# A change to a kernel

A Trainium2 kernel in raw Bass. Each change is traced through the code before it is run; then its result is given, and at the end why.

## The inputs

From the reference program:

~~~python
kernel_name = 'mk_perceiver_d4_seqx_r4_ac1f24'
~~~

The reference program's inputs, by name, type and shape:

~~~text
x: float32 [16, 64, 256]
ctx_768: float32 [16, 1024, 192]
mask_BxS2_bk0: bool [16, 1024]
L0_xattn_Wq: float32 [256, 256]
L0_xattn_Wk: float32 [256, 192]
L0_xattn_Wv: float32 [256, 192]
L0_xattn_Wo: float32 [256, 256]
L0_attn_ln_w: float32 [256]
L0_attn_ln_b: float32 [256]
L0_attn_in_proj_w: float32 [1288, 256]
L0_attn_conv_w: float32 [768, 4]
L0_attn_conv_b: float32 [768]
L0_attn_dt_bias: float32 [8]
L0_attn_A_log: float32 [8]
L0_attn_D: float32 [8]
L0_attn_norm_w: float32 [512]
L0_attn_out_proj_w: float32 [256, 512]
L0_ffn_gate_w: float32 [8, 256]
L0_ffn_up_w: float32 [8, 256, 256]
L0_ffn_up_b: float32 [8, 256]
L0_ffn_down_w: float32 [8, 256, 256]
L0_ffn_down_b: float32 [8, 256]
L0_ffn_sh_up_w: float32 [256, 256]
L0_ffn_sh_up_b: float32 [256]
L0_ffn_sh_down_w: float32 [256, 256]
L0_ffn_sh_down_b: float32 [256]
L1_xattn_Wq: float32 [256, 512]
L1_xattn_Wk: float32 [192, 512]
L1_xattn_Wv: float32 [192, 512]
L1_xattn_Wo: float32 [512, 256]
L1_xattn_bo: float32 [256]
L1_attn_norm_w: float32 [256]
L1_attn_in_proj_w: float32 [1024, 256]
L1_attn_in_proj_b: float32 [1024]
L1_attn_conv_w: float32 [512, 512, 4]
L1_attn_conv_b: float32 [512]
L1_attn_out_proj_w: float32 [256, 512]
L1_attn_out_proj_b: float32 [256]
L1_attn_A_log: float32 [512, 16]
L1_attn_D_param: float32 [512]
L1_attn_dt: float32 [512]
L1_attn_B_param: float32 [512, 16]
L1_attn_C_param: float32 [512, 16]
L1_ffn_gate_w: float32 [8, 256]
L1_ffn_w1: float32 [8, 256, 1024]
L1_ffn_b1: float32 [8, 1024]
L1_ffn_w2: float32 [8, 1024, 256]
L1_ffn_b2: float32 [8, 256]
L2_xattn_Wq: float32 [256, 512]
L2_xattn_Wk: float32 [192, 512]
L2_xattn_Wv: float32 [192, 512]
L2_xattn_Wo: float32 [512, 256]
L2_xattn_bo: float32 [256]
L2_attn_in_proj_w: float32 [1024, 256]
L2_attn_conv_w: float32 [512, 1, 4]
L2_attn_conv_b: float32 [512]
L2_attn_x_proj_w: float32 [48, 512]
L2_attn_dt_proj_w: float32 [512, 16]
L2_attn_dt_proj_b: float32 [512]
L2_attn_A_log: float32 [512, 16]
L2_attn_D: float32 [512]
L2_attn_norm_w: float32 [512]
L2_attn_out_proj_w: float32 [256, 512]
L2_ffn_gate_w: float32 [8, 256]
L2_ffn_correction_bias: float32 [8]
L2_ffn_Wg: float32 [8, 256, 128]
L2_ffn_Wu: float32 [8, 256, 128]
L2_ffn_Wd: float32 [8, 128, 256]
L2_ffn_Wg_s: float32 [256, 128]
L2_ffn_Wu_s: float32 [256, 128]
L2_ffn_Wd_s: float32 [128, 256]
L3_xattn_ln_x_g: float32 [192]
L3_xattn_ln_x_b: float32 [192]
L3_xattn_ln_l_g: float32 [256]
L3_xattn_ln_l_b: float32 [256]
L3_xattn_qn_g: float32 [64]
L3_xattn_kn_g: float32 [64]
L3_xattn_Wq: float32 [256, 256]
L3_xattn_Wkv: float32 [512, 192]
L3_xattn_Wlkv: float32 [512, 256]
L3_xattn_Wo: float32 [256, 256]
L3_xattn_bo: float32 [256]
L3_attn_Wq: float32 [256, 256]
L3_attn_Wk: float32 [256, 256]
L3_attn_Wv: float32 [256, 256]
L3_attn_Wo: float32 [256, 256]
L3_ffn_wg: float32 [256, 8]
L3_ffn_w1: float32 [8, 256, 1024]
L3_ffn_b1: float32 [8, 1024]
L3_ffn_w2: float32 [8, 1024, 256]
L3_ffn_b2: float32 [8, 256]
~~~

## The kernel

This version passes the check below. Parts that the changes do not touch are left out, as marked.

~~~python
from contextlib import ExitStack, contextmanager
import numpy as np
import concourse.bass as bass
from concourse import mybir
ALU = mybir.AluOpType
ACT = mybir.ActivationFunctionType
AX = mybir.AxisListType
F32 = mybir.dt.float32
F32R = mybir.dt.float32r
P = 128
B, T, D = 16, 64, 256
N = B * T
S, DC = 1024, 192
CD = D // P
HALF = 512
SEMS = 40
class Core:
    def __init__(self, nc, dram, ctx):
        self.nc, self.dram = nc, dram
        sb = lambda name, shape: ctx.enter_context(nc.sbuf_tensor(name, shape, F32))
        self.sem_pool = [nc.alloc_semaphore(f"pool{i}") for i in range(SEMS)]
        self.xT = sb("xT", [P, CD, N])
        self.xn = sb("xn", [P, CD, N])
        self.ones = sb("ones", [P, P])
        self.ident = sb("ident", [P, P])
# ... lines 26 to 29 left out
    def stage(self, name, *signals):
        nc = self.nc
        self.count += 1
        tag = f"{name}{self.count}_"
        with ExitStack() as ctx:
            def sb(n, shape, dt=F32):
                return ctx.enter_context(nc.sbuf_tensor(tag + n, shape, dt))
            def ps(n, shape, dt=F32):
                return ctx.enter_context(nc.psum_tensor(tag + n, shape, dt))
            assert len(signals) <= SEMS
            yield (sb, ps, *self.sem_pool[:len(signals)])
        if signals:
            nums = [s.num for s in self.sem_pool[:len(signals)]]
            assert nums == list(range(nums[0], nums[0] + len(nums)))
            nc.all_engine_barrier(sems_to_clear=range(nums[0], nums[-1] + 1))
def load_constants(k):
    nc = k.nc
    with k.stage("load", "landed") as (sb, ps, landed):
        with nc.Block() as block:
            @block.sync
            def _(sp):
                sp.dma_start(k.xT[:], k.dram["xT"]).then_inc(landed, 16)
                sp.dma_start(k.ident[:], k.dram["ident"]).then_inc(landed, 16)
                sp.wait_ge(landed, 32)
            @block.vector
            def _(dve):
                dve.memset(k.ones[:], 1.0)
def store_result(k):
    nc = k.nc
    with k.stage("store", "stored") as (sb, ps, stored):
        with nc.Block() as block:
            @block.sync
            def _(sp):
                sp.dma_start(k.dram["outT"], k.xT[:]).then_inc(stored, 16)
# ... lines 64 to 79 stand in the diff
                if centre:
                    for n, c in items:
                        mm = pe.matmul(mean[:, bass.ts(n, HALF)], k.ones[:], src[:, c, bass.ts(n, HALF)],
# ... lines 83 to 94 stand in the diff
                    if centre:
# ... lines 96 to 105 stand in the diff
                    for n, c in items:
                        dve.wait_ge(mean_ready, n + 1)
# ... lines 108 to 130 stand in the diff
                    for q, (n, c) in enumerate(items):
                        dve.wait_ge(scaled, q + 1)
                        dve.tensor_scalar(dst[:, c, bass.ts(n, HALF)], dst[:, c, bass.ts(n, HALF)], w[:, c:c + 1],
                                          b[:, c:c + 1], ALU.mult, ALU.add)
def every_batch(eng, run):
    with eng.Fori(0, B // 2 - 1) as i:
        run(i * 2, 0, False)
        run(i * 2 + 1, 1, False)
    run(B - 2, 0, False)
    run(B - 1, 1, True)
def context_attention(k, name, heads, scale, bias):
    nc = k.nc
    slot = HALF // heads
    per = P // slot
    NC = HALF // P
    HQ = heads * T
    NJ = HQ // P
    NP = NJ // 2
    NK = S // P
    W = per * T
    KR = DC - P
    with ExitStack() as ctx:
# ... lines 153 to 159 left out
        with nc.sbuf_tensor(name + "_wq", [P, CD, HALF], F32) as wq:
# ... lines 161 to 163 left out
            layernorm(k, k.xT, k.xn, 1e-5)
            project(k, k.xn, wq, CD, NC, lambda act, m, n, bank: act.mul(qT[:, m, bass.ts(n, HALF)], bank, scale))
        with k.stage("att", "t_landed", "n_landed", "q_zero", "q_blocked", "step_t", "step_n", "t_split", "n_split",
                     "q_folded", "q_high", "q_low", "scored", "maxed", "exped", "inverted", "normed", "turned",
                     "probs_high", "probs_low", "mixed", "mix_taken", "projected", "proj_taken") as (
                sb, ps, t_landed, n_landed, q_zero, q_blocked, step_t, step_n, t_split, n_split, q_folded, q_high,
                q_low, scored, maxed, exped, inverted, normed, turned, probs_high, probs_low, mixed, mix_taken,
# ... lines 171 to 194 left out
            with nc.Block() as block:
# ... lines 196 to 213 left out
                def _(pool):
# ... lines 215 to 222 left out
                    def high(to, of):
                        return pool.tensor_tensor(to, of, over(k.ones[:, 0:to.shape[2]], 1, NK), ALU.mult)
# ... lines 225 to 255 left out
                def _(pe):
# ... lines 257 to 263 left out
                    def scores(b, s, j):
# ... lines 265 to 270 left out
                        for n in range(2):
                            to, at = sc[:, j % 2, bass.ts(n, HALF)], bass.ts(n, HALF)
                            pe.matmul(to, h0, cH[:, s, at], start=True, stop=False)
                            pe.matmul(to, h0, cL[:, s, at], start=False, stop=False)
                            pe.matmul(to, l0, cH[:, s, at], start=False, stop=False)
                            pe.matmul(to, h1, cR[:, s, at], start=False, stop=False)
                            mm = pe.matmul(to, l1, cR[:, s, at], start=False, stop=True)
                        mm.then_inc(scored, 1)
                    def turn(b, j):
# ... lines 280 to 284 left out
                        for n in range(NK):
                            mm = pe.transpose(tp[:, n, :], pr[:, j % 2, bass.ts(n, P)], k.ident[:])
                            if n % BANK == BANK - 1:
                                mm.then_inc(turned, 1)
                    def mix(b, s, p):
# ... lines 290 to 294 left out
                        for c in range(2):
                            to = av[:, p % 2, c, :]
                            passes = ((nH, pH), (nH, pL), (nL, pH)) if c == 0 else ((nR, pH), (nR, pL))
                            for n in range(NK):
                                for t, (of, w) in enumerate(passes):
# ... lines 300 to 373 left out
                def _(dve):
# ... lines 375 to 383 left out
                    def invert(b, j):
                        dve.wait_ge(exped, b * NJ + (j + 1))
                        dve.reciprocal(inv[:, j:j + 1], total[:, j:j + 1]).then_inc(inverted, 1)
                        dve.wait_ge(inverted, b * NJ + (j + 1))
# ... lines 388 to 417 left out
NT = N // P
# ... lines 419 to 429 left out
def over(ap, axis, n):
    ap = ap.unsqueeze(axis)
    shape = list(ap.shape)
    shape[axis] = n
    return ap.broadcast_to(shape)
def gate(k, name, combT, top, softmax, eps, factor=1.0, grouped=False, capacity=None):
    nc = k.nc
    comb_dram = k.comb
    with k.stage("gate", "landed", "logits_ready", "scores_in", "scores_out", "counted", "valued", "comb_ready",
# ... lines 439 to 459 left out
        ones = sb("ones", [P, 2 * NT])
# ... lines 461 to 464 left out
        with nc.Block() as block:
# ... lines 466 to 480 left out
            def _(pe):
                pe.wait_ge(landed, 64 + 16 * grouped)
                for t in range(NT):
                    for c in range(CD):
                        mm = pe.matmul(lg_ps[:, t, :], k.xn[:, c, bass.ts(t, P)], gw[:, c, :],
                                       start=c == 0, stop=c == CD - 1)
                mm.then_inc(logits_ready, 1)
                if capacity:
# ... lines 489 to 491 left out
                    pe.matmul(tot_ps[:].rearrange("p a e -> p (a e)"), k.ones[:], flat, start=True,
                              stop=True).then_inc(counted, 1)
                pe.wait_ge(comb_ready, 1)
                for t in range(NT):
                    mm = pe.transpose(ct_ps[0:E, bass.ts(t, P)], comb[:, t, :], k.ident[:])
# ... lines 497 to 506 left out
            def _(dve):
                link = Chain(dve, step)
                tt = dve.tensor_tensor
                def ranks(out, v, e, lower):
                    mine, other = over(v, 3, e), over(v, 2, e)
# ... lines 512 to 516 left out
                    link(tt(q, q, over(lw, 1, NT), ALU.mult))
# ... lines 518 to 520 left out
                if softmax:
                    dve.wait_ge(logits_ready, 1)
                    link(dve.tensor_reduce(row[:, 0, :], lg_ps[:], AX.X, ALU.max))
                    tt(lg[:], lg_ps[:], over(row[:, 0, :], 2, E), ALU.subtract).then_inc(scores_in, 1)
                    dve.wait_ge(scores_out, 1)
                    link(dve.tensor_reduce(row[:, 1, :], ex[:], AX.X, ALU.add))
                    link(dve.reciprocal(row[:, 2, :], row[:, 1, :]))
                    link(tt(pr[:], ex[:], over(row[:, 2, :], 2, E), ALU.mult))
                    choice = pr
                else:
                    dve.wait_ge(scores_out, 1)
                    link(tt(val[:], pr[:], over(bias[:], 1, NT), ALU.add))
# ... lines 533 to 536 left out
                    link(tt(pair, pair, over(grp[:, 2, :, :], 3, 2), ALU.mult))
                    choice = val
                ranks(rank[:], choice[:], E, tri[:])
                if capacity:
# ... lines 541 to 543 left out
                    link(dve.memset(ones[:], 1.0))
                    dve.wait_ge(counted, 1)
                    link(dve.tensor_copy(tot[:], tot_ps[:]))
                    for e in range(E):
                        ins = dve.tensor_tensor_scan(pre[:, :, e], ones[:], tot[:, :, e], 0.0, ALU.mult, ALU.add)
# ... lines 549 to 563 left out
                link(dve.tensor_scalar(row[:, 0, :], row[:, 0, :], eps, 1.0 / factor, ALU.add, ALU.mult))
                link(dve.reciprocal(row[:, 1, :], row[:, 0, :]))
# ... lines 566 to 568 left out
                tt(comb[:], lg[:], over(row[:, 1, :], 2, E), ALU.mult).then_inc(comb_ready, 1)
# ... lines 570 to 572 left out
def split_weights(pool, k, ready, done, parts, raw):
    ones = k.ones[:]
    for (high, low), x in zip(parts, raw):
        tiles = lambda ap: ap.rearrange("p c (j q) -> p (c j) q", q=P)
        n = x.shape[1] * x.shape[2] // P
        pool.tensor_tensor(tiles(high), tiles(x), over(ones, 1, n), ALU.mult).then_inc(ready, 1)
# ... lines 579 to 582 left out
def experts(k, name, hidden, func, gated, up_bias, down_bias, shared, gate_args):
# ... lines 584 to 588 left out
    R = 4
    LAG = 2 + gated
    LAST = E if shared else E - 1
    with ExitStack() as ctx:
# ... lines 593 to 604 left out
        layernorm(k, k.xT, k.xn, 1e-5)
        gate(k, name, combT, **gate_args)
        with k.stage("moe", "w0_landed", "w1_landed", "c0_landed", "c1_landed", "high_ready", "split_ready",
                     "x_high", "x_low", "up_done", "activated", "weighed", "high_taken", "scaled", "down_done",
                     "closed", "gated_in") as (
                sb, ps, w0_landed, w1_landed, c0_landed, c1_landed, high_ready, split_ready, x_high, x_low,
                up_done, activated, weighed, high_taken, scaled, down_done, closed, gated_in):
# ... lines 612 to 625 left out
            with nc.Block() as block:
# ... lines 627 to 676 left out
                def _(pe):
                    for u in range(4):
                        pe.matmul(y_ps[:, u, :], k.ident[:], k.xT[:, u // 2, bass.ts(u % 2, HALF)],
# ... lines 680 to 685 left out
                    def up(first, q, s, j):
                        pe.wait_ge(weighed, first + (q + 1))
                        at, half = bass.ts(j // 2, P), bass.ts(j % 2, HALF)
                        for g in range(UP):
                            for c in range(CD):
                                mm = product(up_ps[:, q % RP, g, :], wuH[:, s, g * CD + c, at],
                                             wuL[:, s, g * CD + c, at], xH[:, c, half], xL[:, c, half],
                                             c == 0, c == CD - 1)
                        mm.then_inc(up_done, 1)
                    def down(first, q, s, j, last):
                        pe.wait_ge(scaled, first + (q + 1))
# ... lines 697 to 701 left out
                    def run(items, first, arrive, last=False):
                        for q in range(len(items) + LAG):
                            if q < len(items):
                                s, j = items[q]
# ... lines 706 to 708 left out
                            if q >= LAG:
                                down(first, q - LAG, *items[q - LAG], last)
# ... lines 711 to 721 left out
                def _(act):
                    act.copy(xH[:, 0, :], k.xn[:, 0, :]).then_inc(x_high, 1)
                    act.copy(xH[:, 1, :], k.xn[:, 1, :]).then_inc(x_high, 1)
                    def run(items, first, arrive):
                        for q in range(len(items) + 1):
                            if q < len(items):
                                s, j = items[q]
# ... lines 729 to 746 left out
                    for u in range(4):
                        x = k.xT[:, u // 2, bass.ts(u % 2, HALF)]
# ... lines 749 to 753 left out
                def _(dve):
                    dve.sem_inc(weighed, RP)
                    for c in range(CD):
                        dve.wait_ge(x_high, c + 1)
                        dve.tensor_tensor(xL[:, c, :], k.xn[:, c, :], xH[:, c, :].bitcast(F32), ALU.subtract
                                          ).then_inc(x_low, 1)
                    def run(items, first, weighted):
                        for q in range(len(items) + 1):
                            if q < len(items):
                                s, j = items[q]
# ... lines 764 to 778 left out
                            if q >= 1:
                                at = (q - 1) % R
                                dve.wait_ge(high_taken, first + q)
                                dve.tensor_tensor(hsL[:, at, :], hs[:, at, :], hsH[:, at, :].bitcast(F32),
                                                  ALU.subtract).then_inc(scaled, 1)
# ... lines 784 to 795 left out
def project(k, src, weights, chunks_in, tiles, drain):
    nc = k.nc
    RING = 4
    items = [(m, n) for m in range(tiles) for n in range(2)]
    with k.stage("proj", "ready", "taken") as (sb, ps, ready, taken):
        bank = ps("bank", [P, RING, HALF])
        with nc.Block() as block:
            @block.tensor
            def _(pe):
                pe.wait_ge(k.weights, k.due)
                for q, (m, n) in enumerate(items):
# ... lines 807 to 813 left out
            def _(act):
                act.wait_ge(k.weights, k.due)
                for q, (m, n) in enumerate(items):
                    act.wait_ge(ready, q + 1)
                    drain(act, m, n, bank[:, q % RING, :]).then_inc(taken, 1)
def add_projection(k, src, weights, chunks_in, more=None, bias=None):
    nc = k.nc
    with k.stage("out", "summed", "added") as (sb, ps, summed, added):
        y_ps = ps("y_ps", [P, 4, HALF])
        with nc.Block() as block:
# ... lines 824 to 833 left out
            def _(dve):
                dve.wait_ge(k.weights, k.due)
                for c in range(CD):
                    if more is not None:
                        dve.tensor_tensor(k.xT[:, c, :], k.xT[:, c, :], more[:, c, :], ALU.add).then_inc(added, 1)
                for u in range(CD * 2):
                    m, n = u // 2, u % 2
                    x = k.xT[:, m, bass.ts(n, HALF)]
# ... lines 842 to 848 left out
def causal_conv(k, raw, out, w, b, chunks_in):
    nc = k.nc
    with k.stage("conv", "tapped", "convolved") as (sb, ps, tapped, convolved):
# ... lines 852 to 858 left out
                                      ALU.mult, ALU.add).then_inc(tapped, 1)
                for s in range(1, 4):
                    for c in range(chunks_in):
                        a, r = by_batch(acc[:, c, :]), by_batch(raw[:, c, :])
                        dve.wait_ge(tapped, (s - 1) * chunks_in + c + 1)
                        dve.scalar_tensor_tensor(a[:, :, s:], r[:, :, 0:T - s], w[:, c, 3 - s:4 - s], a[:, :, s:],
                                                 ALU.mult, ALU.add).then_inc(tapped, 1)
            @block.scalar
            def _(act):
                for c in range(chunks_in):
                    act.wait_ge(tapped, 3 * chunks_in + c + 1)
                    act.activation(out[:, c, :], acc[:, c, :], ACT.Silu)
def multiply(k, out, a, b, chunks_in):
    nc = k.nc
    with nc.Block() as block:
        @block.vector
        def _(dve):
            for c in range(chunks_in):
                dve.tensor_tensor(out[:, c, :], a[:, c, :], b[:, c, :], ALU.mult)
def state_space_duality(k):
    nc = k.nc
    H, DI = 8, 512
    IC = DI // P
    layernorm_src = k.xT
    with ExitStack() as ctx:
        keep = lambda n, shape: ctx.enter_context(nc.sbuf_tensor(f"ssd_{n}", shape, F32))
        win = keep("win", [P, CD, 11 * P])
        wout = keep("wout", [P, IC, D])
        cw = keep("cw", [P, 6, 4])
        cb = keep("cb", [P, 6])
        dcol = keep("dcol", [P, IC])
        nw = keep("nw", [P, IC])
        ln = keep("ln", [P, 2, CD])
        dtb = keep("dtb", [H, 2])
        sel = keep("sel", [H, H, P])
        bar = keep("bar", [P, P])
        fresh = keep("fresh", [H, N])
        u = keep("u", [P, CD, N])
        zs = keep("zs", [P, IC, N])
        y = keep("y", [P, IC, N])
        dt = keep("dt", [H, 2, N])
        xc = keep("xc", [P, 6, N])
        d = k.dram
        prefetch(k, (ln[:], d["L0_attn_ln"]), (win[:], d["L0_attn_in"]), (wout[:], d["L0_attn_out"]),
                 (cw[:], d["L0_attn_cw"]), (cb[:], d["L0_attn_cb"]), (dcol[:], d["L0_attn_D"]),
                 (nw[:], d["L0_attn_nw"]), (dtb[:], d["L0_attn_dt"]), (sel[:], d["pick8"]), (bar[:], d["bar"]),
                 (fresh[:], d["fresh"].partition_broadcast(H)))
        layernorm(k, layernorm_src, k.xn, 1e-5)
        layernorm(k, k.xn, u, 1e-5, affine=(ln[:, 0, :], ln[:, 1, :]))
        with nc.sbuf_tensor("ssd_raw", [P, 6, N], F32) as raw:
            def drain(act, m, n, bank):
                if m < IC:
                    return act.activation(zs[:, m, bass.ts(n, HALF)], bank, ACT.Silu)
                if m < IC + 6:
                    return act.copy(raw[:, m - IC, bass.ts(n, HALF)], bank)
                return act.activation(dt[:, 0, bass.ts(n, HALF)], bank[0:H, :], ACT.Identity, bias=dtb[:, 0:1])
            project(k, u, win, CD, 11, drain)
            causal_conv(k, raw, xc, cw, cb, 6)
        softplus(k, dt[:, 0:1], 1, rows=H)
        with k.stage("dt", "a_ready", "step") as (sb, ps, a_ready, step):
            t2 = sb("t2", [H, N])
            na = sb("na", [H, 1])
            with nc.Block() as block:
                @block.scalar
                def _(act):
                    act.activation(na[:], dtb[:, 1:2], ACT.Exp).then_inc(a_ready, 1)
                @block.vector
                def _(dve):
                    link = Chain(dve, step)
                    dve.wait_ge(a_ready, 1)
                    link(dve.tensor_scalar(t2[:], dt[:, 0, :], na[:, 0:1], -1.0, ALU.mult, ALU.mult))
                    dve.tensor_tensor_scan(dt[:, 1, :], fresh[:], t2[:], 0.0, ALU.mult, ALU.add)
        with k.stage("ssd", "tile_in", "grams", "cums", "cols_ready", "x_turned", "cols_taken", "diffed", "masked",
# ... lines 932 to 943 left out
            with nc.Block() as block:
# ... lines 945 to 956 left out
                def _(pe):
                    def before(t, s):
                        pe.wait_ge(tile_in, t * 2 + 2)
                        pe.matmul(g_ps[:, s, 0:P], xin[:, s, IC, :], xin[:, s, IC + 1, :], start=True, stop=True)
                        pe.transpose(g_ps[:, s, P:P + H], din[:, s, 1, :], k.ident[0:H, 0:H])
                        pe.transpose(g_ps[:, s, P + H:P + 2 * H], din[:, s, 0, :],
                                     k.ident[0:H, 0:H]).then_inc(cols_ready, 1)
# ... lines 964 to 967 left out
                        for c in range(IC):
                            mm = pe.transpose(x_ps[:, s, bass.ts(c, P)], xin[:, s, c, :], k.ident[:])
# ... lines 970 to 990 left out
                def _(dve):
                    dve.sem_inc(diffed, 1)
                    def before(t, s):
# ... lines 994 to 997 left out
                        dve.tensor_tensor(dec[:, s], c_ps[:], over(cols[:, s, 0:H], 2, P),
                                          ALU.subtract).then_inc(diffed, 1)
                        dve.wait_ge(x_turned, t + 1)
                        dve.tensor_tensor(xdt[:, s, :].rearrange("p (h q) -> p h q", h=H),
                                          x_ps[:, s, :].rearrange("p (h q) -> p h q", h=H),
                                          over(cols[:, s, H:2 * H], 2, 64), ALU.mult).then_inc(x_scaled, 1)
                        dve.wait_ge(diffed, t + 2)
                        dve.tensor_tensor(dec[:, s], dec[:, s], over(bar[:], 1, H), ALU.add).then_inc(masked, 1)
                    def after(t, s):
                        dve.wait_ge(decayed, t + 1)
                        dve.tensor_tensor(dec[:, s], dec[:, s], over(g_ps[:, s, 0:P], 1, H),
# ... lines 1009 to 1020 left out
        layernorm(k, y, y, 1e-5, affine=(nw, None), centre=False, width=IC)
        add_projection(k, y, wout, IC, more=k.xn)
def long_convolution(k):
# ... lines 1024 to 1027 left out
    with ExitStack() as ctx:
# ... lines 1029 to 1049 left out
        layernorm(k, k.xT, k.xn, 1e-5)
        with k.stage("kern", "act_in", "act_out", "step") as (sb, ps, act_in, act_out, step):
# ... lines 1052 to 1056 left out
            with nc.Block() as block:
# ... lines 1058 to 1068 left out
                def _(dve):
# ... lines 1070 to 1073 left out
                    tt(x[:], a[:], over(sg[:], 2, NS), ALU.mult).then_inc(act_in, 1)
                    dve.wait_ge(act_in, 1)
                    for c in range(IC):
                        ins = tt(e[:, c], over(x[:, c], 1, T), over(iota[:], 2, NS), ALU.mult)
# ... lines 1078 to 1083 left out
                    link(dve.reciprocal(a[:], x[:]))
# ... lines 1085 to 1087 left out
                    for c in range(IC):
                        dve.wait_ge(act_out, 3 + c)
                        link(tt(e[:, c], e[:, c], over(th[:, c], 1, T), ALU.mult))
                        link(dve.tensor_reduce(kern[:, c, :], e[:, c], AX.X, ALU.add))
                    dve.tensor_tensor(kern[:, :, 0:1], kern[:, :, 0:1], over(dts[:, 1], 2, 1), ALU.add)
        with nc.sbuf_tensor("lc_pad", [P, IC, B * (T + PAD)], F32) as pad:
            padded = pad[:].rearrange("p c (b t) -> p c b t", t=T + PAD)
            with nc.sbuf_tensor("lc_u", [P, CD, N], F32) as u:
# ... lines 1096 to 1099 left out
                layernorm(k, k.xn, u, 1e-6, affine=(nw, None), centre=False)
# ... lines 1101 to 1106 left out
            with k.stage("fullconv", "ready", "taken", "lagged", "diag_ready", "diag_used") as (
                    sb, ps, ready, taken, lagged, diag_ready, diag_used):
                RING = 4
                bank = ps("bank", [P, 4, HALF])
                last = ps("last", [P, 2, HALF])
                diag = sb("diag", [P, RING, P])
                items = [(m, n) for m in range(IC) for n in range(2)]
                halves = lambda ap, n: by_batch(ap[:, bass.ts(n, HALF)])
                with nc.Block() as block:
                    @block.tensor
                    def _(pe):
                        for q, (m, n) in enumerate(items):
# ... lines 1119 to 1126 left out
                        pe.wait_ge(taken, len(items))
                        for lag in range(T):
                            pe.wait_ge(diag_ready, lag + 1)
                            for n in range(2):
                                x, to = halves(xs[:, IC - 1, :], n), by_batch(last[:, n, :])
                                mm = pe.matmul(to[:, :, lag:], diag[:, lag % RING, :], x[:, :, 0:T - lag],
# ... lines 1133 to 1135 left out
                    def _(act):
                        for q, (m, n) in enumerate(items):
# ... lines 1138 to 1140 left out
                        for lag in range(T):
                            if lag >= RING:
                                act.wait_ge(diag_used, lag - RING + 1)
                            act.activation(diag[:, lag % RING, :], k.ident[:], ACT.Identity,
                                           scale=kern[:, IC - 1, lag:lag + 1]).then_inc(diag_ready, 1)
# ... lines 1146 to 1164 left out
        add_projection(k, y, wout, IC, more=k.xn, bias=outb)
def softplus(k, v, parts, rows=P):
    nc = k.nc
    with k.stage("softplus", "absed", "exped", "shifted", "logged", "topped", "lost") as (
            sb, ps, absed, exped, shifted, logged, topped, lost):
        e = sb("e", [rows, parts, N])
        w = sb("w", [rows, parts, N])
        with nc.Block() as block:
# ... lines 1173 to 1181 left out
            def _(dve):
# ... lines 1183 to 1191 left out
                for c in range(parts):
                    dve.wait_ge(exped, c + 1)
                    dve.wait_ge(topped, parts + c + 1)
                    dve.tensor_scalar(w[:, c, :], e[:, c, :], 1.0, None, ALU.add).then_inc(shifted, 1)
                for c in range(parts):
                    dve.wait_ge(shifted, c + 1)
                    dve.scalar_tensor_tensor(e[:, c, :], w[:, c, :], -1.0, e[:, c, :], ALU.add,
                                             ALU.subtract).then_inc(lost, 1)
                for c in range(parts):
                    dve.wait_ge(lost, c + 1)
                    dve.tensor_tensor(v[:, c, :], v[:, c, :], e[:, c, :], ALU.subtract).then_inc(shifted, 1)
                for c in range(parts):
                    dve.wait_ge(logged, c + 1)
                    dve.wait_ge(shifted, parts + c + 1)
                    dve.tensor_tensor(v[:, c, :], v[:, c, :], w[:, c, :], ALU.add)
def selective_scan(k):
# ... lines 1208 to 1212 left out
    with ExitStack() as ctx:
# ... lines 1214 to 1221 left out
        with ExitStack() as early:
# ... lines 1223 to 1234 left out
            layernorm(k, k.xT, k.xn, 1e-5)
# ... lines 1236 to 1239 left out
            project(k, k.xn, win, CD, 2 * IC, drain)
            causal_conv(k, raw, xc, cw, cb, IC)
            project(k, xc, wx, IC, 1, lambda act, m, n, bank: act.copy(xd[:, 0, bass.ts(n, HALF)], bank[0:3 * NS, :]))
            with k.stage("bc", "stored") as (sb, ps, stored):
# ... lines 1244 to 1257 left out
        with k.stage("scan", "rows_landed", "a_ready", "in_taken", "decay_out", "decay_ready", "drive_ready",
# ... lines 1259 to 1261 left out
            RING = 4
# ... lines 1263 to 1272 left out
            with nc.Block() as block:
# ... lines 1274 to 1352 left out
                def _(pe):
                    for g in range(2):
                        with pe.Fori(0, IC) as c:
                            it = c + g * IC
                            for n in range(NS):
# ... lines 1358 to 1360 left out
                                pe.matmul(y_ps[:], k.ident[:], hc[:, n % RING, :], start=n == 0,
                                          stop=n == NS - 1).then_inc(summed, 1)
        with k.stage("skip", "skipped") as (sb, ps, skipped):
# ... lines 1364 to 1372 left out
        layernorm(k, y, y, 1e-8, affine=(nw, None), centre=False, width=IC)
        add_projection(k, y, wout, IC)
def correlation_attention(k):
# ... lines 1376 to 1379 left out
    with ExitStack() as ctx:
# ... lines 1381 to 1388 left out
        layernorm(k, k.xT, k.xn, 1e-5)
        with k.stage("centre", "step") as (sb, ps, step):
            mean = sb("mean", [P, CD * 2 * heads])
            with nc.Block() as block:
                @block.vector
                def _(dve):
# ... lines 1395 to 1399 left out
                    dve.tensor_tensor(w, w, over(mean[:], 2, dk), ALU.subtract)
        with k.stage("qk", "ready", "squared", "var_ready", "copied", "added") as (
                sb, ps, ready, squared, var_ready, copied, added):
            sq = sb("sq", [P, 2, HALF])
            bank = ps("bank", [P, 2, HALF])
            vbank = ps("vbank", [P, 2, HALF])
            items = [(m, n) for m in range(2 * IC) for n in range(2)]
            with nc.Block() as block:
                @block.tensor
                def _(pe):
                    for q in range(len(items) + 1):
                        if q < len(items):
                            m, n = items[q]
                            if q >= 2:
                                pe.wait_ge(squared, q - 1)
                            for c in range(CD):
                                mm = pe.matmul(bank[:, q % 2, :], wqk[:, c, bass.ts(m, P)],
                                               k.xn[:, c, bass.ts(n, HALF)], start=c == 0, stop=c == CD - 1)
                            mm.then_inc(ready, 1)
                        if q >= 1:
                            if q >= 3:
                                pe.wait_ge(added, q - 2)
                            pe.wait_ge(squared, q)
                            pe.matmul(vbank[:, (q - 1) % 2, :], vmat[:], sq[:, (q - 1) % 2, :], start=True,
                                      stop=True).then_inc(var_ready, 1)
                @block.scalar
                def _(act):
                    for q, (m, n) in enumerate(items):
                        act.wait_ge(ready, q + 1)
                        act.copy(qk[:, m, bass.ts(n, HALF)], bank[:, q % 2, :]).then_inc(copied, 1)
                        if q >= 2:
                            act.wait_ge(var_ready, q - 1)
                        act.activation(sq[:, q % 2, :], bank[:, q % 2, :], ACT.Square).then_inc(squared, 1)
                @block.vector
                def _(dve):
                    for q, (m, n) in enumerate(items):
                        x = qk[:, m, bass.ts(n, HALF)]
                        dve.wait_ge(copied, q + 1)
                        dve.wait_ge(var_ready, q + 1)
                        dve.tensor_tensor(x, x, vbank[:, q % 2, :], ALU.add).then_inc(added, 1)
        with k.stage("corr", "zeroed", "batch_in", "v_ready", "v_taken", "scored", "shifted", "exped", "normed",
                     "turned", "turned_v", "mixed", "out_taken", "step") as (
                sb, ps, zeroed, batch_in, v_ready, v_taken, scored, shifted, exped, normed, turned, turned_v,
# ... lines 1443 to 1454 left out
            with nc.Block() as block:
                @block.gpsimd
                def _(pool):
# ... lines 1458 to 1460 left out
                    def take(b, s):
                        if not (isinstance(b, int) and b == 0):
                            pool.wait_ge(batch_in, b * (per + 1))
                        pool.tensor_copy(xb[:, s], over(k.xn[:, :, bass.ds(b * T, T)], 2, 2)).then_inc(batch_in, 1)
# ... lines 1465 to 1476 left out
                def _(pe):
# ... lines 1478 to 1488 left out
                    def turn(b, s):
                        pe.wait_ge(normed, b + 1)
                        for m in range(IC):
                            mm = pe.transpose(t_ps[:, m, :], sm[:, s, 2 * m:2 * m + 2, :].rearrange(
                                "p a t -> p (a t)"), k.ident[:])
# ... lines 1494 to 1512 left out
                def _(act):
                    act.sem_inc(v_taken, 1)
                    act.sem_inc(out_taken, 1)
                    def before(b, s):
                        act.wait_ge(v_ready, b + 1)
                        act.copy(vb[:, s, :], v_ps[:]).then_inc(v_taken, 1)
                        act.wait_ge(shifted, b + 1)
# ... lines 1520 to 1531 left out
                def _(dve):
                    def shift(b, s):
# ... lines 1534 to 1536 left out
                        dve.tensor_tensor(sm[:, s], s_ps[:, s], over(row[:, s, 0, :], 2, T),
                                          ALU.subtract).then_inc(shifted, 1)
                    def norm(b, s):
# ... lines 1540 to 1542 left out
                        dve.reciprocal(row[:, s, 2, :], row[:, s, 1, :]).then_inc(step, 1)
                        dve.wait_ge(step, b * 3 + 3)
                        dve.tensor_tensor(sm[:, s], sm[:, s], over(row[:, s, 2, :], 2, T),
# ... lines 1546 to 1557 left out
def masked_cross_attention(k):
# ... lines 1559 to 1561 left out
    NK = S // P
# ... lines 1563 to 1565 left out
    with ExitStack() as ctx:
# ... lines 1567 to 1587 left out
        layernorm(k, k.xT, k.xn, 1e-5)
        layernorm(k, k.xn, lat, 1e-5, affine=(lnl[:, 0, :], lnl[:, 1, :]))
        with k.stage("fold", "spread", "bias_ready", "scaled", "sums_ready", "centred", "split", "step",
                     "cleared", "cast") as (
                sb, ps, spread, bias_ready, scaled, sums_ready, centred, split, step, cleared, cast):
# ... lines 1593 to 1596 left out
            with nc.Block() as block:
                @block.tensor
                def _(pe):
                    pe.wait_ge(spread, 2)
# ... lines 1601 to 1603 left out
                    pe.wait_ge(scaled, 3)
                    for c in range(2):
                        mm = pe.matmul(s_ps[:], k.ones[:], wc[:, c, :], start=c == 0, stop=c == 1)
# ... lines 1607 to 1611 left out
                def _(dve):
                    dve.wait_ge(k.weights, k.due)
                    for c in range(2):
                        dve.tensor_scalar(bB[:, c, :], k.ones[:], lnx[:, 1, c:c + 1], None, ALU.mult
                                          ).then_inc(spread, 1)
# ... lines 1617 to 1621 left out
                    for c in range(3):
                        dve.tensor_scalar(wc[:, c, :], wc[:, c, :], lnx[:, 0, c:c + 1], None, ALU.mult
                                          ).then_inc(scaled, 1)
                    dve.tensor_copy(bkb[:], b_ps[:, 0:IC * P])
                    dve.wait_ge(sums_ready, 1)
                    dve.wait_ge(scaled, 3)
                    for c, rows in ((0, P), (1, KR), (2, P)):
                        dve.scalar_tensor_tensor(wc[0:rows, c, :], s_ps[0:rows, :], -1.0 / DC, wc[0:rows, c, :],
                                                 ALU.mult, ALU.add).then_inc(centred, 1)
                    dve.wait_ge(centred, 3)
# ... lines 1632 to 1644 left out
        with k.stage("qnorm", "squared", "summed", "shifted", "rooted", "step") as (
                sb, ps, squared, summed, shifted, rooted, step):
            sq = sb("sq", [P, IC, N])
            n_ps = ps("n_ps", [P, IC, N])
            with nc.Block() as block:
                @block.scalar
                def _(act):
                    act.activation(sq[:], qT[:], ACT.Square).then_inc(squared, 1)
                    act.wait_ge(summed, 1)
                    act.activation(sq[:], n_ps[:], ACT.Sqrt, scale=1.0 / dk).then_inc(rooted, 1)
                @block.tensor
                def _(pe):
                    pe.wait_ge(squared, 1)
                    for c in range(IC):
                        for n in range(2):
                            mm = pe.matmul(n_ps[:, c, bass.ts(n, HALF)], pair[:], sq[:, c, bass.ts(n, HALF)],
# ... lines 1661 to 1663 left out
                def _(dve):
                    link = Chain(dve, step)
                    dve.wait_ge(rooted, 1)
                    link(dve.tensor_scalar(sq[:], sq[:], 1e-8, None, ALU.max))
                    link(dve.reciprocal(sq[:], sq[:]))
                    dve.scalar_tensor_tensor(qT[:], qT[:], qg[:, 0:1], sq[:], ALU.mult, ALU.mult)
        attend_masked(k, wl, wkH, wkL, wv, bkb, bars, lat, qT, oT)
        add_projection(k, oT, wo, IC, bias=bo)
def attend_masked(k, wl, wkH, wkL, wv, bkb, bars, lat, qT, oT):
# ... lines 1673 to 1675 left out
    KW = IC * P
    NK = S // P
# ... lines 1678 to 1680 left out
    KUSES = G + 1
# ... lines 1682 to 1684 left out
    with k.stage("mx", "t_landed", "n_landed", "set_up", "batch_in", "split_step",
                 "split_ready", "xs_ready", "var_ready", "var_rooted", "rs_ready", "kproj", "kp_taken", "squared",
                 "sums_ready", "sums_rooted", "keys_ready", "turned", "taken0", "taken1", "scored",
                 "maxed", "exped", "inverted", "mixed", "normed", "mix_turned", "mix_taken", "projected",
                 "out_taken", "step") as (
            sb, ps, t_landed, n_landed, set_up, batch_in, split_step, split_ready,
            xs_ready, var_ready, var_rooted, rs_ready, kproj, kp_taken, squared, sums_ready, sums_rooted,
            keys_ready, turned, taken0, taken1, scored, maxed, exped, inverted, mixed, normed,
# ... lines 1693 to 1707 left out
        sq = sb("sq", [P, NK + 1, KW])
# ... lines 1709 to 1732 left out
        with nc.Block() as block:
# ... lines 1734 to 1755 left out
            def _(pool):
# ... lines 1757 to 1764 left out
                def take(b, s):
                    pool.tensor_copy(lb[:, s], lat[:, :, bass.ds(b * T, T)]).then_inc(batch_in, 1)
                    pool.tensor_copy(pick[:, s, :], k.ident[:, bass.ds(b, 1)].broadcast_to([P, P])).then_inc(batch_in, 1)
# ... lines 1768 to 1773 left out
                def scale(b, s):
                    pool.wait_ge(rs_ready, b + 1)
                    pool.tensor_tensor(xs[:, s, :, 0:DC], land[:], over(rs[:, s, :], 2, DC), ALU.mult
# ... lines 1777 to 1806 left out
            def _(pe):
# ... lines 1808 to 1811 left out
                def project_keys(i, s, g):
# ... lines 1813 to 1819 left out
                    if g < G:
                        for t in range(2):
                            at, bank = bass.ts(2 * g + t, P), to[:, bass.ts(t, KW)]
# ... lines 1823 to 1872 left out
                def turn_mix(i, s, c):
                    pe.wait_ge(normed, (i * 2 + s) * IC + (c + 1))
                    pe.transpose(av[:, 2 * P:3 * P], mix[:, 0:P], k.ident[:])
                    pe.transpose(av[0:KR + 1, 3 * P:4 * P], mix[:, P:DC + 1], k.ident[:]).then_inc(mix_turned, 1)
# ... lines 1877 to 1935 left out
            def _(act):
# ... lines 1937 to 1943 left out
                def square(i, s, part):
# ... lines 1945 to 1947 left out
                    act.activation(sq[:, j, :], kv[:, j, :], ACT.Square).then_inc(squared, 1)
                def root_var(i, s):
                    act.wait_ge(var_ready, i * 2 + (s + 1))
                    act.activation(mv[:, :, 1], mv[:, :, 1], ACT.Sqrt).then_inc(var_rooted, 1)
                def root_sums(i, s):
                    act.wait_ge(sums_ready, (i * 2 + s) * 2 + 2)
                    act.activation(rn[:], rn[:], ACT.Sqrt, scale=1.0 / dk).then_inc(sums_rooted, 1)
# ... lines 1955 to 1999 left out
            def _(dve):
# ... lines 2001 to 2008 left out
                def variance(link):
# ... lines 2010 to 2015 left out
                    dve.tensor_tensor(mv[:, :, 1], mv[:, :, 1], mv[:, :, 0], ALU.add).then_inc(var_ready, 1)
                def invert_std(i, s):
                    dve.wait_ge(var_rooted, i * 2 + (s + 1))
                    dve.reciprocal(rs[:, s, :], mv[:, :, 1]).then_inc(rs_ready, 1)
                def take_keys(i, s, g):
# ... lines 2021 to 2024 left out
                    at = kp[:, (s * KUSES + g) % 2, :]
# ... lines 2026 to 2034 left out
                def sums(i, s, part):
                    dve.wait_ge(squared, (i * 2 + s) * 2 + (part + 1))
# ... lines 2037 to 2039 left out
                def norm_keys(i, s, link):
# ... lines 2041 to 2044 left out
                    dve.tensor_tensor(keys, keys, over(rn[:], 3, dk), ALU.mult).then_inc(keys_ready, 1)
# ... lines 2046 to 2050 left out
                def scale_latents(i, s, c):
                    b = i * 2 + s
                    dve.wait_ge(exped, b * IC + (c + 1))
                    dve.reciprocal(col[:, 2, c:c + 1], col[:, 1, c:c + 1]).then_inc(inverted, 1)
                    dve.wait_ge(inverted, b * (2 * IC) + (2 * c + 1))
                    dve.tensor_scalar(sm[:, c, S:KEYS], sm[:, c, S:KEYS], col[:, 2, c:c + 1], None, ALU.mult
                                      ).then_inc(inverted, 1)
# ... lines 2058 to 2158 left out
    both = lambda g, u: np.concatenate([chunks(g), chunks(u)], 1)
# ... lines 2160 to 2254 left out
~~~

## The check

Each version is built for the chip and then run in the instruction-level simulator with its race detector on. The run must end, and the outputs must be finite and agree with the reference within bounds. A version can fail by a data race, a semaphore race, a deadlock, NaN or inf, wrong values, a read of memory that it has not written, or a refusal by the build. The simulator fills memory that was never written with NaN and refuses most reads of bytes that still belong to an earlier tile.

## Change 1, to the kernel above

~~~diff
--- before.py
+++ after.py
@@ -64,16 +64,20 @@
                 sp.wait_ge(stored, 16)
 def layernorm(k, src, dst, eps, affine=None, centre=True, width=CD):
     nc = k.nc
-    with k.stage("ln", "mean_ready", "centred", "squared", "var_ready", "shifted", "rooted",
-                 "inverted", "scaled") as (
-            sb, ps, mean_ready, centred, squared, var_ready, shifted, rooted, inverted, scaled):
+    TH = HALF // P
+    with k.stage("ln", "mean_ready", "centred", "squared", "var_ready", "shifted", "rooted", "inverted",
+                 "diag_ready", "spread_ready", "scaled") as (
+            sb, ps, mean_ready, centred, squared, var_ready, shifted, rooted, inverted, diag_ready,
+            spread_ready, scaled):
         mean = ps("mean", [P, N])
-        var = ps("var", [P, N])
+        var = ps("var", [P, 2, TH])
+        spread = ps("spread", [P, N])
         sq = sb("sq", [P, width, N])
-        rstd = sb("rstd", [P, N])
+        rstd = sb("rstd", [P, 2, TH])
+        diag = sb("diag", [P, 2, TH, P])
         cen = sb("cen", [P, width, N]) if centre else None
         x = cen if centre else src
-        items = [(n, c) for n in range(N // HALF) for c in range(width)]
+        items = [(n, c) for n in range(2) for c in range(width)]
         with nc.Block() as block:
             @block.tensor
             def _(pe):
@@ -83,12 +87,17 @@
                                        start=c == 0, stop=c == width - 1)
                         if c == width - 1:
                             mm.then_inc(mean_ready, 1)
-                for q, (n, c) in enumerate(items):
-                    pe.wait_ge(squared, q + 1)
-                    mm = pe.matmul(var[:, bass.ts(n, HALF)], k.ones[:], sq[:, c, bass.ts(n, HALF)],
-                                   start=c == 0, stop=c == width - 1)
-                    if c == width - 1:
-                        mm.then_inc(var_ready, 1)
+                for n in range(2):
+                    pe.wait_ge(squared, (n + 1) * width)
+                    for t in range(TH):
+                        for c in range(width):
+                            mm = pe.matmul(var[:, n, t:t + 1], sq[:, c, bass.ts(n * TH + t, P)], k.ones[:, 0:1],
+                                           start=c == 0, stop=c == width - 1)
+                    mm.then_inc(var_ready, 1)
+                for n in range(2):
+                    pe.wait_ge(diag_ready, n + 1)
+                    pe.matmul(spread[:, bass.ts(n, HALF)], k.ones[:], diag[:, n].rearrange("p t q -> p (t q)"),
+                              start=True, stop=True).then_inc(spread_ready, 1)
             @block.scalar
             def _(act):
                 for q, (n, c) in enumerate(items):
@@ -96,10 +105,9 @@
                         act.wait_ge(centred, q + 1)
                     act.activation(sq[:, c, bass.ts(n, HALF)], x[:, c, bass.ts(n, HALF)], ACT.Square,
                                    scale=(width * P) ** -0.5).then_inc(squared, 1)
-                for n in range(N // HALF):
+                for n in range(2):
                     act.wait_ge(shifted, n + 1)
-                    act.activation(rstd[:, bass.ts(n, HALF)], rstd[:, bass.ts(n, HALF)], ACT.Sqrt
-                                   ).then_inc(rooted, 1)
+                    act.activation(rstd[:, n], rstd[:, n], ACT.Sqrt).then_inc(rooted, 1)
             @block.vector
             def _(dve):
                 if centre:
@@ -108,23 +116,25 @@
                         dve.scalar_tensor_tensor(cen[:, c, bass.ts(n, HALF)], mean[:, bass.ts(n, HALF)],
                                                  -1.0 / (width * P), src[:, c, bass.ts(n, HALF)],
                                                  ALU.mult, ALU.add).then_inc(centred, 1)
-                for n in range(N // HALF):
+                for n in range(2):
                     dve.wait_ge(var_ready, n + 1)
-                    dve.tensor_scalar(rstd[:, bass.ts(n, HALF)], var[:, bass.ts(n, HALF)], eps, None,
-                                      ALU.add).then_inc(shifted, 1)
-                for n in range(N // HALF):
+                    dve.tensor_scalar(rstd[:, n], var[:, n], eps, None, ALU.add).then_inc(shifted, 1)
+                for n in range(2):
                     dve.wait_ge(rooted, n + 1)
-                    dve.reciprocal(rstd[:, bass.ts(n, HALF)], rstd[:, bass.ts(n, HALF)]).then_inc(inverted, 1)
+                    dve.reciprocal(rstd[:, n], rstd[:, n]).then_inc(inverted, 1)
+                    dve.wait_ge(inverted, n + 1)
+                    dve.tensor_tensor(diag[:, n], over(k.ident[:], 1, TH), over(rstd[:, n], 2, P), ALU.mult
+                                      ).then_inc(diag_ready, 1)
                 if centre:
                     dve.wait_ge(centred, len(items))
                 for q, (n, c) in enumerate(items):
                     at = bass.ts(n, HALF)
-                    dve.wait_ge(inverted, n + 1)
+                    dve.wait_ge(spread_ready, n + 1)
                     if affine and affine[1] is None:
-                        dve.scalar_tensor_tensor(dst[:, c, at], x[:, c, at], affine[0][:, c:c + 1], rstd[:, at],
+                        dve.scalar_tensor_tensor(dst[:, c, at], x[:, c, at], affine[0][:, c:c + 1], spread[:, at],
                                                  ALU.mult, ALU.mult)
                     else:
-                        dve.tensor_tensor(dst[:, c, at], x[:, c, at], rstd[:, at], ALU.mult).then_inc(scaled, 1)
+                        dve.tensor_tensor(dst[:, c, at], x[:, c, at], spread[:, at], ALU.mult).then_inc(scaled, 1)
                 if affine and affine[1] is not None:
                     w, b = affine
                     dve.wait_ge(k.weights, k.due)
~~~

### Trace

1. The diff, hunk by hunk.
- Head of `layernorm`: adds `TH = HALF // P` = 4 and semaphores `diag_ready` and `spread_ready` (11 signals). `var` shrinks from [P, 1024] to PSUM [P, 2, 4]; `spread` [P, 1024] is new in PSUM; `rstd` becomes [P, 2, 4]; `diag` [P, 2, 4, 128] is new in SBUF.
- TensorE: the variance matmuls become one-column products with `sq` stationary; two `spread` matmuls are added.
- ScalarE: `Sqrt` on `rstd[:, n]`, four columns.
- VectorE, first part: add eps from `var[:, n]`, reciprocal, a wait on `inverted`, and the `diag` product.
- VectorE, last part: scaling reads `spread[:, at]` after `spread_ready`.

2. Space and semaphore count. The old `rstd` took 1024*4 = 4096 bytes per partition. The new pair takes 32 + 2*4*128*4 = 4128 bytes, so growth is 32 bytes. `assert len(signals) <= SEMS` holds at 11 of 40. PSUM data is 4096 + 32 + 4096 bytes, well under 16 KiB. Does the 32-byte `var` push `spread` off a bank boundary? The printed code does not show the allocator's placement, and the Trainium skill does not say how this builder pads. No refusal can be inferred from an unseen placement.

3. Does the arithmetic still give the reference's reciprocal standard deviation? For n=0, t=0, `sq[:, c, bass.ts(n * TH + t, P)]` is the [128, 128] stationary operand for tokens 0..127, and the moving operand is `k.ones[:, 0:1]`. By the skill page on TensorE the product is lhsT.T @ rhs, so `var[m, 0, 0]` is the sum over features of `sq[feature, token m]`. In the middle, n=0, t=3 takes tokens 384..511; the last, n=1, t=3, takes 896..1023. `Square` keeps `scale=(width * P) ** -0.5`, so the sum is the mean square.

4. Back to row layout: `diag[:, n]` is the identity [P, 4, 128] times `rstd[:, n]` broadcast over 128, so `diag[k, t, q]` is `rstd[k, n, t]` if k = q and otherwise 0. With `k.ones[:]` stationary, `spread[m, n*512 + t*128 + q]` sums over k to `rstd[q, n, t]`. That is token n*512 + t*128 + q, on every partition. The values match what the old `rstd` held.

5. Operands. The spread matmul has 512 moving columns and a 512-column fp32 output. The variance output is [128, 1] fp32. The final `tensor_tensor` and `scalar_tensor_tensor` read one tensor from PSUM (`spread`) and one from SBUF (`x`), within the limit of one PSUM input for VectorE. `diag` uses SBUF operands that start at partition 0, so there are no differing quadrants. `over` is a module-level function, defined before any call runs.

6. Who writes the new inputs? `k.ident` comes from a DMA followed by `sp.wait_ge(landed, 32)`, and `k.ones` from a `memset`, both in `load_constants`, whose stage ends with an all-engine barrier. All eight columns of `var` are written before their reads, and all of `diag[:, n]` before `diag_ready`. No unwritten byte is read.

7. Accumulation in the shared bank. `var[:, 0, 0:4]` and `var[:, 1, 0:4]` total 32 bytes. Does `start=True` on t=1 spoil t=0? The c loop is innermost: for width 2, t=0 runs start, stop, and only then t=1 starts. `first_mm` clears bits and leaves data, so finished columns survive. The groups never interleave, and the sums stay right.

8. Semaphores, for width 2. PE waits `squared` 2 then 4; ACT makes four increments. `var_ready` becomes 1 and 2, DVE makes `shifted` 1 and 2, ACT makes `rooted` 1 and 2, DVE makes `inverted` 1 and 2 and `diag_ready` 1 and 2, and PE makes `spread_ready` 1 and 2. PE issues both variance halves before its first `diag_ready` wait, so no cycle forms. Each counter has one producing engine. With width 4 the `squared` waits are 4 and 8, of eight increments.

9. The in-place calls `layernorm(k, y, y, ..., centre=False)`: may DVE overwrite `src` while ACT still squares it? DVE's first write follows `spread_ready` 1, which PE raises after passing `squared` at 2*width. Every `Square` has completed by then. The reciprocal to `diag` dependency on DVE is held by the added `dve.wait_ge(inverted, n + 1)`.

10. Bank sharing between engines. The old `var` put n=0 and n=1 in separate 2 KiB banks. The new one is 32 bytes, so both halves occupy one bank (unless it happened to straddle a boundary, which its place after a 4 KiB `mean` does not suggest). PE raises `var_ready` 1 after n=0 and then waits only `pe.wait_ge(squared, (n + 1) * width)`, that is 4, before writing `var[:, 1, 0]`. DVE waits `var_ready` 1 and issues `dve.tensor_scalar(rstd[:, n], var[:, n], eps, ...)`, reading `var[:, 0, :]`.

11. Does anything order that read against the n=1 writes? PE's condition comes from ACT's squares, which depend on `centred` or on nothing from DVE. `shifted` 1, which would show that the read is over, is awaited by ACT only after its last square, and PE awaits `diag_ready` only after both halves. So the read and PE's n=1 writes are unordered, on all 128 partitions. The skill page on PSUM says any two engines on one bank and quadrant at once collide, even at disjoint columns, so different addresses do not excuse it.

12. How close in time are they? With centring, DVE reaches the read after its fourth centring op, while ACT may still be squaring the last 512 columns. Without centring, two or more squares of 512 columns lie between the two `squared` thresholds, and the read covers four columns. An actual overlap is therefore unlikely on a nominal schedule. A detector that judges by ordering and bank would report it; one that needs the accesses to coincide or overlap in bytes might not.

13. Remaining places. `spread` n=1 is written while DVE reads n=0; if the tensor starts on a bank boundary, these are separate banks. `mean` is not shared with them. The affine tail with `w, b` still waits `scaled`, which the `else` branch raises.

14. Weighing: values, counts, space and in-place order all close. The one fault found is the unordered PE write and DVE read inside the single `var` bank, met in the first `layernorm`. The forecast is a bank-level data race, tempered by the small time window and disjoint bytes.

Verdict before the run: it fails with a data race (chance of passing: 42 in 100).

### Result

The version failed with a data race.

~~~text
PsumBankConflict: PSUM bank conflict (core 0): PE WRITE(ln2_var) and the earlier DVE READ(ln2_var) both use PSUM bank 2, partitions 0-31, and nothing orders them: the earlier instruction is DVE instruction #6 and engine PE is only synchronized with DVE instructions through #5.
Prior Instruction I-156 : DVE TensorScalarPtr wait:S[pool3]>=1 out=[dt.float32@ln2_rstd_set:[[8, 128], [1, 4]]] in=[dt.float32@ln2_var_set:[[8, 128], [1, 4]], 0.00001] op0=AluOpType.add reverse0=False op1=AluOpType.bypass reverse1=False apply_transpose=False is_tensor_scalar_addr=False is_scalar_tensor_tensor=False is_tensor_tensor_scan=False negate_second_output=False  update:S[pool4]++1
Current Instruction I-119 :  PE Matmult wait:S[pool2]>=4 out=[dt.float32@ln2_var_set+4:[[8, 128], [1, 1]]] in=[dt.float32@ones_set:[[128, 128], [1, 1]], dt.float32@ln2_sq_set+512:[[2048, 128], [1, 128]]] start_tensor_calc=True stop_tensor_calc=False tile_size=(128, 128) tile_position=(0, 0) 
~~~

## Trying a fix

Steps 10 and 11 found it: `ln2_var` in bank 2, DVE's read after `pool3` (`var_ready`) >= 1, PE's write after `pool2` (`squared`) >= 4. Each half needs its own bank; padding `var` also leaves `spread` starting on a bank boundary, which an added wait would not.

~~~diff
--- before.py
+++ after.py
@@ -71,5 +71,5 @@
             spread_ready, scaled):
         mean = ps("mean", [P, N])
-        var = ps("var", [P, 2, TH])
+        var = ps("var", [P, 2, HALF])
         spread = ps("spread", [P, N])
         sq = sb("sq", [P, width, N])
@@ -119,5 +119,5 @@
                 for n in range(2):
                     dve.wait_ge(var_ready, n + 1)
-                    dve.tensor_scalar(rstd[:, n], var[:, n], eps, None, ALU.add).then_inc(shifted, 1)
+                    dve.tensor_scalar(rstd[:, n], var[:, n, 0:TH], eps, None, ALU.add).then_inc(shifted, 1)
                 for n in range(2):
                     dve.wait_ge(rooted, n + 1)
~~~

With `mean` in banks 0 and 1, `var` fills banks 2 and 3 and `spread` banks 4 and 5, so each half of each tensor is alone in a bank. The read slice covers exactly the four columns written. PSUM rises to 12 KiB of 16; SBUF and all semaphore counts stay. The main risk is a later fault that this early one hid, or an unprinted PSUM tensor alive around `layernorm`; both seem unlikely. Chance of passing: 90 in 100.

The patched version passed the check.

The pass confirms both edits together; the version was not run on a chip. The patch cures the fault, adds no wait, and gives up only the compact `var`. "Each half needs its own bank" is too strong, since a wait ordering the read before the write would also do. "Which an added wait would not" is unproven: no run shows where `spread` began in the failing version.

## Why change 1 failed

The deciding rule, from the PSUM skill page and the message, is that two engines on one bank and quadrant must be ordered even at disjoint columns. In the original kernel `bass.ts(n, HALF)` on `[P, N]` put the halves 2048 bytes apart, in two banks.

A chip can be harmed: if the two accesses coincide in time, the page gives `PSUM_COLLISION` and mostly wrong data for the reader. How often they coincide was not run.

The trace in hindsight. The forecast was right, and by the real cause. Steps 10 and 11 decided it. Steps 1 and 2 miscount the signals: the new list has ten names, eight old and two added, not 11; the assertion against `SEMS` = 40 holds either way.

The result settles step 10's straddling proviso and step 12's doubt about the detector: it judges by ordering and bank, not by overlapping bytes. Step 12's "unlikely on a nominal schedule" is a timing guess, not run. Steps 2 and 13 leave the placement of `spread` open, and neither the message nor the patched version's pass settles it for the failing version.

To carry over. When a change shrinks a PSUM tensor whose parts one engine writes while another reads, recompute which 2 KiB bank each part occupies. If parts now share a bank and quadrant, look for a wait that orders the earlier part's read before the later part's write.
